# A change to a kernel

A Trainium2 kernel in Tile. Each change is traced through the code before it is run; then its result is given, and at the end why.

## The inputs

From the reference program:

~~~python
kernel_name = 'mk_gnn_ffn_d2_gnn_r16_4c6610'
~~~

The reference program's inputs, by name, type and shape:

~~~text
x: float32 [3125, 256]
src: int32 [103125]
dst: int32 [103125]
L0_gnn_W1: float32 [256, 256]
L0_gnn_al1: float32 [256]
L0_gnn_ar1: float32 [256]
L0_gnn_b1: float32 [256]
L0_gnn_W2: float32 [256, 256]
L0_gnn_al2: float32 [256]
L0_gnn_ar2: float32 [256]
L0_gnn_b2: float32 [256]
L0_gnn_W3: float32 [256, 256]
L0_gnn_al3: float32 [256]
L0_gnn_ar3: float32 [256]
L0_gnn_b3: float32 [256]
L0_ffn_gate_w: float32 [256, 16]
L0_ffn_gate_b: float32 [16]
L0_ffn_w1: float32 [16, 256, 512]
L0_ffn_w2: float32 [16, 256, 512]
L0_ffn_w3: float32 [16, 512, 256]
L1_gnn_W: float32 [256, 256]
L1_gnn_M: float32 [256, 256]
L1_ffn_W1: float32 [256, 1024]
L1_ffn_b1: float32 [1024]
L1_ffn_Wg: float32 [1024, 8]
L1_ffn_bg: float32 [8]
L1_ffn_Wd: float32 [8, 1024, 256]
L1_ffn_bd: float32 [8, 256]
~~~

## The kernel

This version passes the check below. Parts that the changes do not touch are left out, as marked.

~~~python
from contextlib import ExitStack
import math
import concourse.bass as bass
import concourse.tile as tile
from concourse import mybir
from concourse.bass import ds
from concourse.masks import make_identity
from concourse._compat import with_exitstack
F32 = mybir.dt.float32
F16 = mybir.dt.float16
BF16 = mybir.dt.bfloat16
I32 = mybir.dt.int32
# ... lines 13 to 19 left out
P = 128
N = 3125
NT = 25
# ... lines 23 to 119 left out
             tc.tile_pool(name="acc", bufs=1, space=PSUM) as ap_, \
# ... lines 121 to 129 left out
                    acc = ap_.tile([P, 4, 512], F32, name="acc")
# ... lines 131 to 194 left out
    ps = pp.tile([P, D], F32, name="ps_m")
# ... lines 196 to 206 left out
    at = wp.tile([P, n, e], F32, name="fm_at")
    nc.vector.tensor_tensor(at, p, m[:, :, None].to_broadcast([P, n, e]), op=OP.is_equal)
    places = iota[:, None, :].to_broadcast([P, n, e])
    nc.vector.tensor_tensor(at, at, places, op=OP.mult)
# ... lines 211 to 224 left out
def attention_layers(tc, x, ident, eps, ct, neg, src, dst, layers):
    nc = tc.nc
    with tc.tile_pool(name="gw", bufs=1) as cp, tc.tile_pool(name="gh", bufs=2) as hp:
# ... lines 228 to 250 left out
        with tc.tile_pool(name="gr", bufs=1) as rp, tc.tile_pool(name="gb", bufs=2) as bp, \
# ... lines 252 to 256 left out
            for i in range(3):
# ... lines 258 to 265 left out
                for b in range(NT):
# ... lines 267 to 280 left out
                    acc = op_.tile([P, D + 1], F32, name="acc")
# ... lines 282 to 304 left out
                    yT = wp.tile([P, KD, P], F32, name="yT")
                    nc.scalar.activation(yT, ps, AF.Relu)
                    project(nc, mp, h_next[:, b, :D], yT, ws[i + 1])
# ... lines 308 to 310 left out
def expert_layer(tc, x, xnT, iota, gate_w, gate_b, w1, w2, w3):
    nc = tc.nc
    with tc.tile_pool(name="e1", bufs=1) as cp, tc.tile_pool(name="ew", bufs=2) as ep, \
         tc.tile_pool(name="eh", bufs=2) as hp, tc.tile_pool(name="es", bufs=3) as sp:
# ... lines 315 to 453 left out
EACH = 3
SHARE = P // 2
SUBS = NX0 * (CAP0 - EACH * P) // SHARE
# ... lines 457 to 469 left out
    before = cp.tile([P, P], BF16, name="before")
    nc.gpsimd.memset(before, 1.0)
    nc.gpsimd.affine_select(before, before, pattern=[[1, P]], compare_op=OP.is_gt, fill=0.0, base=0,
                            channel_multiplier=-1)
# ... lines 474 to 479 left out
def keep_warm(nc, ps, held, rows, times):
    for _ in range(times):
        nc.tensor.matmul(ps, held, rows, start=True, stop=True)
# ... lines 483 to 491 left out
class Router:
# ... lines 493 to 496 left out
        self.before, self.every = count
# ... lines 498 to 530 left out
        tiles = range(t0, t0 + n)
# ... lines 532 to 616 left out
    def finish(self, cp, pp, over):
# ... lines 618 to 637 left out
        slot = cp.tile([1, SUBS], F32, name="more_slot")
        nc.gpsimd.iota(slot, pattern=[[1, SUBS]], base=0, channel_multiplier=0, allow_small_or_imprecise_dtypes=True)
        last = cp.tile([1, SUBS], F32, name="more_last")
        nc.gpsimd.iota(last, pattern=[[0, SUBS // 2], [SHARE, 2]], base=NX0 * NP, channel_multiplier=0,
# ... lines 642 to 651 left out
        nc.vector.tensor_tensor(slot, slot, skip, op=OP.subtract)
        nc.vector.tensor_scalar(slot, slot, float(SHARE), float(EACH * P), op0=OP.mult, op1=OP.add)
        nc.vector.scalar_tensor_tensor(slot, expert, float(NP), slot, op0=OP.mult, op1=OP.add)
        nc.vector.tensor_tensor(table[:, 1], slot, last, op=OP.min)
class FirstExpert:
    def __init__(self, tc, room, ident, rows, sums, w1, w2, w3):
# ... lines 658 to 661 left out
        parts = [KD * HID0, KD * HID0, nh * D, EACH * ROW0, KD * EACH * P, nh * EACH * P, EACH]
        at = [sum(parts[:k]) for k in range(len(parts) + 1)]
        a, b, o, xs, xsT, hid, who = (room[:, at[k]:at[k + 1]] for k in range(len(parts)))
# ... lines 665 to 678 left out
            ps = pp.tile([P, KD, P], F32, name="ps_m")
# ... lines 680 to 686 left out
            self.ps[j] = ap_.tile([P, 2, CHUNK], F32, name="acc")
# ... lines 688 to 690 left out
    def glu(self, j):
        nc, ps = self.nc, self.ps.pop(j)
# ... lines 693 to 696 left out
        ps = pp.tile([P, D], F32, name="ps_m")
# ... lines 698 to 706 left out
def routed_experts(tc, expert, big, room, ident, rows, sums, places, w1, w2, w3, load):
# ... lines 708 to 710 left out
    with tc.tile_pool(name="rw", bufs=3) as ep, tc.tile_pool(name="rx", bufs=2) as xp, \
         tc.tile_pool(name="rs", bufs=2) as sp, tc.tile_pool(name="ry", bufs=3) as yp, \
# ... lines 713 to 716 left out
        parts = [KD * HID0, KD * HID0, nh * D, nq * ROW0, KD * nq * P]
        at_1 = [sum(parts[:k]) for k in range(len(parts) + 1)]
# ... lines 719 to 778 left out
        def first_more(slot):
            xs = mp.tile([P, ROW0], F32, name="xs1")
            own = []
            for h, (a, b, o) in enumerate(places_of):
                k = 2 * slot + h
                e = nc.values_load(places[0:1, 0, k:k + 1], engines=(mybir.EngineType.SP,), min_val=0,
                                   max_val=NX0 - 1, skip_runtime_bounds_check_because="min with the last expert")
# ... lines 786 to 817 left out
        def second_more(slot, xs, hid, own):
            ps = po.tile([P, D], F32, name="ps_o")
            for j in range(nh):
                for half, _, _, o in own:
                    nc.tensor.matmul(ps[half], hid[:, j, half], o[:, j], start=(j == 0), stop=(j == nh - 1))
            for half, *_ in own:
# ... lines 824 to 835 left out
        for e in range(1, NX0):
# ... lines 837 to 844 left out
            second(e, xs, hid, o, (lambda: more.append(turn_more(*more.pop()))) if more else None)
            if more:
                second_more(*more.pop())
# ... lines 848 to 860 left out
def routed_top1(tc, big, x, xnT, ident, iota, count, weights, rows, out, over):
    nc = tc.nc
    before, every = count
    (a, b1, (g, fold), gb), (d, wd, bd) = weights
    nh = HID1 // P
    with tc.tile_pool(name="u1", bufs=1) as cp:
# ... lines 867 to 884 left out
        rest = cp.tile([1, 1], I32, name="rest")
        end = cp.tile([1, 4, 2 * NX1], F32, name="end")
        nc.vector.memset(end, 0.0)
        last = cp.tile([1, 4, 2 * NX1], F32, name="last")
        nc.vector.memset(last, 0.0)
        with tc.tile_pool(name="uh", bufs=2) as hp, tc.tile_pool(name="uw", bufs=2) as wp, \
# ... lines 891 to 959 left out
            whole = cp.tile([1, NX1], F32, name="n_whole")
            nc.vector.tensor_copy(whole, ni)
# ... lines 962 to 966 left out
            slot = cp.tile([1, SLOTS], F32, name="slot")
# ... lines 968 to 983 left out
            nc.vector.scalar_tensor_tensor(own, whole, float(P), total, op0=OP.mult, op1=OP.is_lt)
            nc.vector.tensor_copy(last[:, 0, NX1:], own)
            for j in range(3):
                nc.vector.tensor_tensor(last[:, j + 1, NX1:], last[:, j, NX1:], last[:, j, NX1 - (1 << j):-(1 << j)],
                                        op=OP.add)
            last = last[:, 3, NX1:]
            many = cp.tile([1, 2], F32, name="many")
            nc.vector.tensor_scalar(many[:, 0:1], end[:, NX1 - 1:], float(USUAL), None, op0=OP.is_gt)
            nc.vector.tensor_scalar(many[:, 1:2], last[:, NX1 - 1:], float(2 * USUAL_PAIRS), None, op0=OP.is_gt)
            nc.vector.tensor_tensor(rest, many[:, 0:1], many[:, 1:2], op=OP.max)
# ... lines 994 to 997 left out
            nc.vector.tensor_tensor(which, last[:, None, :].to_broadcast([1, 2 * PAIRS, NX1]),
                                    order[:, :, None].to_broadcast([1, 2 * PAIRS, NX1]), op=OP.is_equal)
            nc.vector.tensor_tensor(which, which, own[:, None, :].to_broadcast([1, 2 * PAIRS, NX1]), op=OP.mult)
            nc.vector.tensor_scalar(whole, whole, float(P), -float(NX1 * NP), op0=OP.mult, op1=OP.add)
            nc.vector.tensor_tensor(whole, whole, first[0:1], op=OP.add)
            of = cp.tile([1, 2 * PAIRS, NX1], F32, name="of")
            at = cp.tile([1, 2 * PAIRS], F32, name="at")
            for row, by in ((1, whole), (0, iota[0:1])):
# ... lines 1006 to 1009 left out
        blocks = [block(big, ROW).rearrange("p t d -> p (t d)") for _ in range(2)]
        def slots(which, pairs, pools):
            xp, sp, tp, po = pools
            whole = slice(0, P)
# ... lines 1014 to 1025 left out
                    out=out, out_offset=bass.IndirectOffsetOnAxis(ap=who, axis=0), in_=y, in_offset=None,
                    bounds_check=N - 1, oob_is_err=False))
            def halves(k):
                e = nc.values_load(ends[0:1, 0, k:k + 1], engines=(mybir.EngineType.SP,), min_val=0,
                                   max_val=NX1 - 1, skip_runtime_bounds_check_because="min with the last expert")
                to = blocks[k // 3 % 2][:, k % 3 * nh * D:(k % 3 + 1) * nh * D].rearrange("p (j f) -> p j f", f=D)
                nc.sync.dma_start(to, wd[ds(e, 1)].rearrange("o (k p) f -> p (o k) f", p=P))
                return e, to
            ready = None
            loaded = {}
            for s, of, parts in [(s, table, [whole]) for s in which] + \
                    [(2 * s, ends, [slice(0, SHARE), slice(SHARE, P)]) for s in pairs]:
                hs = xp.tile([P, ROW1], F32, name="hs")
                bias = xp.tile([P, D], F32, name="bias")
                own = []
                soon = [k for k in range(2 * pairs[0], 2 * pairs[-1] + 2) if k not in loaded]
                if of is table and s >= LATER and s % 2 == 0 and soon:
                    loaded[soon[0]] = halves(soon[0])
                for k, part in enumerate(parts):
                    rs = part.stop - part.start
                    if of is ends:
                        e, to = loaded.get(s + k) or halves(s + k)
                        own.append((part, lambda j, to=to: to[:, j]))
                    else:
                        e = nc.values_load(of[0:1, 0, s:s + 1], engines=(mybir.EngineType.PE, mybir.EngineType.SP),
                                           min_val=0, max_val=NX1 - 1,
                                           skip_runtime_bounds_check_because="min with the last expert")
                        own.append((part, lambda j, e=e: d[:, ds(e, 1), j, :].rearrange("p o f -> p (o f)")))
                    at = nc.values_load(of[0:1, 1, s + k:s + k + 1], engines=(mybir.EngineType.SP,), min_val=0,
                                        max_val=NX1 * NP, skip_runtime_bounds_check_because="min with the spare tile")
                    for c, n in ((0, ROW1),) if s or of is ends else ((0, HID1 // 2), (HID1 // 2, ROW1 - HID1 // 2)):
                        nc.sync.dma_start(hs[part, c:c + n], rows[ds(at, rs), c:c + n])
                    nc.sync.dma_start(bias[part], bd[ds(e, 1), :].to_broadcast([rs, D]))
                hsT = xp.tile([P, nh, P], F32, name="hsT")
                for h in range(0, nh, 4):
                    ps = tp.tile([P, 4, P], F32, name="ps_cols")
                    for j in range(4):
                        nc.tensor.transpose(ps[:, j], hs[:, (h + j) * P:(h + j + 1) * P], ident)
                    nc.scalar.copy(hsT[:, h:h + 4], ps)
                if ready:
                    multiply(*ready)
                ready = hs, hsT, bias, own
            multiply(*ready)
        def pools(stack, bufs):
            return [stack.enter_context(tc.tile_pool(name=name, bufs=b, **kw)) for name, b, kw in (
                ("vx", min(4, bufs), {}), ("vs", bufs, {}), ("vpt", min(4, bufs), dict(space=PSUM)),
                ("vpo", min(3, bufs), dict(space=PSUM)))]
        with ExitStack() as stack:
            slots(range(USUAL), range(USUAL_PAIRS), pools(stack, 6))
        more = nc.values_load(rest[0:1, 0:1], min_val=0, max_val=1, skip_runtime_bounds_check_because="0 or 1")
        with tc.If(more > 0), ExitStack() as stack:
            slots(range(USUAL, SLOTS), range(USUAL_PAIRS, PAIRS), pools(stack, 2))
PAIR = 2 * P
GROUPS = [(c, min(PAIR, N - c)) for c in range(0, N, PAIR)]
LIMIT = 60.0
WARM = 24
FIND = [(0, 2), (1, 12), (3, 4), (4, 16)]
FINISH = [(0, 20), (2, 16), (4, 4), (5, 16)]
PARTS_OF = [(a, c, n) for a, (c, n) in enumerate(GROUPS)]
LATE = 3
LAST_PARTS = PARTS_OF[:10] + PARTS_OF[12:] + PARTS_OF[10:11] + [(11, 11 * PAIR + q, P) for q in (0, P)]
TERMS = 18
EARLIER = 16
EARLY = 8
# ... lines 1090 to 1095 stand in the diff
SLOTS_OF = [(FEW, HEAVY)] + [(t, OWN) for t in range(FEW)]
BATCH_OF = 4
BATCHES_OF = [(t, k, min(BATCH_OF, n - k)) for t, n in SLOTS_OF for k in range(0, n, BATCH_OF)]
RING = 5
LANDED = 19.0
FETCH = 11
BEGIN = 0
RANK = [(5, 0), (5, 4), (5, 6), (5, 9), (5, 14), (5, 17), (6, 8)]
EVERY = 1.31
STEP, LAST_STEP = 0.976, 0.25
HELD = 64.0
def attention_weights(tc, cp, one, layers, i, behind=None):
    nc = tc.nc
    w, al, ar, b = layers[i]
    we = cp.tile([P, KD, D + 2], F32, name="we")
    at = cp.tile([P, 2, D], F32, name="wa")
    bt = cp.tile([P, D], F32, name="wb")
    if behind is not None:
        for to in (we[:, 0], at[:, 0], at[:, 1], bt):
            nc.gpsimd.tensor_copy(to[:, 0:1], behind)
    nc.sync.dma_start(at[:, 0], spread(al, D))
    nc.sync.dma_start(at[:, 1], spread(ar, D))
    nc.sync.dma_start(we[:, :, :D], w.rearrange("(k p) f -> p k f", p=P))
    def products(behind=None):
        nc.sync.dma_start(bt, spread(b, D))
        junk = one.tile([P, D], F32, name="wjunk")
        if behind is not None:
            nc.vector.tensor_copy(junk[:, 0:1], behind)
        for k in range(KD):
            for j in range(2):
                nc.vector.scalar_tensor_tensor(junk, we[:, k, :D], 1.0, at[:, j], op0=OP.mult, op1=OP.mult,
                                               accum_out=we[:, k, D + j:D + j + 1])
    return we, bt, products
def counts_of(counts, a):
    n = PAIR if a < len(GROUPS) - 1 else 64
    return counts[:, a * NT * PAIR:a * NT * PAIR + NT * n].rearrange("p (s d) -> p s d", d=n)
def block(big, d=D):
    return big.tile([P, NT * ROW], F32, name="big")[:, :NT * d].rearrange("p (t d) -> p t d", d=d)
class Sources:
    def __init__(self, tc, big, small):
        self.nc = tc.nc
        self.h = block(big, ROW)
        self.rho = self.h[:, :, D + 1]
        self.lr = small.tile([P, 2, NT], F32, name="lr")
        for to in (self.h[:, NT - 1], self.lr[:, :, NT - 1]):
            self.nc.gpsimd.memset(to, 0.0)
    def put(self, pp, t, r, xTs, w, at=()):
        self.keep(t, r, self.multiply(pp, r, xTs, w, at))
    def multiply(self, pp, r, xTs, w, at=()):
        nc, pss = self.nc, []
        for i, xT in enumerate(xTs):
            ps = at[i] if i < len(at) else pp.tile([P, D + 2], F32, name="ps_m")
            for k in range(KD):
                nc.tensor.matmul(ps[:r], xT[:, k], w[:, k], start=(k == 0), stop=(k == KD - 1))
            pss.append(ps)
        return pss
    def keep(self, t, r, pss):
        nc, n = self.nc, len(pss)
        for i, ps in enumerate(pss):
            nc.vector.tensor_scalar(self.lr[:r, :, t + i], ps[:r, D:], -HELD, HELD, op0=OP.max, op1=OP.min)
        nc.scalar.activation(self.h[:r, t:t + n, D], self.lr[:r, 0, t:t + n], AF.Exp, scale=0.2)
        nc.scalar.activation(self.rho[:r, t:t + n], self.lr[:r, 0, t:t + n], AF.Exp, scale=0.8)
        for i, ps in enumerate(pss):
            nc.scalar.activation(self.h[:r, t + i, :D], ps[:r, :D], AF.Copy, scale=self.h[:r, t + i, D:D + 1])
def dense_attention(tc, dram, counts, x_in, big, ident, eps, layers, src, dst, rows, high, make_router, over, count,
                    make_first, during):
    nc = tc.nc
    with tc.tile_pool(name="dw", bufs=1) as cp, tc.tile_pool(name="dwl", bufs=2) as wl, \
         tc.tile_pool(name="dsm", bufs=2) as small:
        top = cp.tile([P, 4], F32, name="top")
        x = block(big)
        with tc.tile_pool(name="dp", bufs=6) as pmp, tc.tile_pool(name="ds", bufs=2) as sp, \
             tc.tile_pool(name="dpa", bufs=2, space=PSUM) as ap_, \
             tc.tile_pool(name="dpm", bufs=2, space=PSUM) as pp:
# ... lines 1170 to 1180 left out
            steps = apart.rank(pp, counter.iota_s)
            prepare = {(2, 20): apart.bounds}
            prepare.update({at: lambda: next(steps, None) for at in RANK})
            pairs = [range(-(-c // (BATCH * WIN)), -(-(c + n) // (BATCH * WIN))) for c, n in GROUPS]
# ... lines 1185 to 1198 left out
            turned = ap_.tile([P, 2, CHUNK], F32, name="acc")
            made = ap_.tile([P, 2, CHUNK], F32, name="acc")
            for _ in range(WARM):
                nc.tensor.matmul(turned[:PP, 0, :4 * PP], locator.less[:locator.rows, 0],
                                 locator.less[:locator.rows, 0:4].rearrange("p q w -> p (q w)"), start=True, stop=True)
            def turn(a):
                c, n = GROUPS[a]
                xTs = []
                for j, q in enumerate(range(0, n, P)):
# ... lines 1208 to 1214 left out
                    xT = sp.tile([P, KD, P], F32, name=f"yT{j}")
# ... lines 1216 to 1224 left out
            for a, (c, n) in enumerate(GROUPS):
                pairs_now = [ahead.pop(0) for _ in range(min(1, len(ahead)) if 2 * a >= EARLY else 0)]
                for pair in pairs_now:
                    counter.make(pair, 0)
                while stats and len(stats) > (NT - EARLY) * (EARLY // 2 - a - 2) // (EARLY // 2 - 1):
                    statistics(stats.pop(0), 1)
# ... lines 1231 to 1233 left out
                later = turn(a + 1) if a + 1 < len(GROUPS) else None
                now.put(pp, c // P, min(P, n), xTs, we, [made[:, a % 2, :D + 2]])
                xTs = later
                for pair in pairs_now:
                    counter.add(kp, pair)
            def terms(now, part):
                c, n = part[1:3]
                ps = pp.tile([P, PAIR], F32, name="ps_m")
                for q in range(0, n, P):
                    nc.tensor.transpose(ps[:, q:q + P], now.lr[:, 1, (c + q) // P:(c + q) // P + 1].to_broadcast([P, P]),
                                        ident)
                tau = sp.tile([P, PAIR], F32, name="tau")
                nc.scalar.activation(tau[:, :n], ps[:, :n], AF.Exp, scale=-0.8)
                return tau
            def onward_steps(at, y, t, r, name, nxt, w, save):
                held = {}
                def turn():
                    ps = pp.tile([P, KD, P], F32, name="ps_m")
                    for k in range(KD):
                        nc.tensor.transpose(ps[:, k, :r], y()[:r, k * P:(k + 1) * P], ident[:r, :r])
                    yT = held["yT"] = sp.tile([P, KD, P], F32, name=name)
                    nc.scalar.activation(yT[:, :, :r], ps[:, :, :r], AF.Relu)
                def multiply():
                    ps, = nxt.multiply(pp, r, [held["yT"][:, :, :r]], w)
                    raw = raws[0].tile([P, D + 2], F32, name="raw", bufs=2)
                    nc.scalar.copy(raw[:r], ps[:r])
                    held["ps"] = [raw]
                def keep():
                    nxt.keep(t, r, held["ps"])
                    if save:
                        save.save(nxt, t, r)
                return [(at, turn), (at + 1, multiply), (at + 4, keep)]
            third = ExitStack()
            later = []
            tau_next = None
            now_step = [0]
            raws, soon = [None], []
            fills = []
            for i in range(3):
                last = i == 2
                bt_i = bt
                if last:
                    wp = third.enter_context(tc.tile_pool(name="ro", bufs=2))
                    rp = third.enter_context(tc.tile_pool(name="ror", bufs=4))
                    zp = third.enter_context(tc.tile_pool(name="rop", bufs=1, space=PSUM))
                    router = make_router(third.enter_context(tc.tile_pool(name="roc", bufs=1)))
                    expert = make_first(block(big, ROW).rearrange("p t d -> p (t d)"))
                    nxt, we_n = None, None
                else:
                    nxt = Sources(tc, big, small)
                    we_n, bt, products = attention_weights(tc, wl, cp, layers, i + 1, now.rho[:, NT - 1:])
                    products()
                apart_now, now_apart = i == 1, []
                if apart_now:
                    hold = ExitStack()
                    hp = hold.enter_context(tc.tile_pool(name="hp", bufs=1))
                    raws[0] = hp
                    hq = hold.enter_context(tc.tile_pool(name="hq", bufs=1, space=PSUM))
                    def finished(t, acc, b=bt_i, nxt=nxt, w=we_n):
                        col = hp.tile([P, 1], F32, name="apart_col", bufs=2)
                        nc.vector.tensor_scalar(col, acc[:, D:], 1e-30, None, op0=OP.max)
                        nc.vector.reciprocal(col, col)
                        nc.vector.scalar_tensor_tensor(acc[:, :D], acc[:, :D], col, b, op0=OP.mult, op1=OP.add)
                        soon.extend(onward_steps(now_step[0] + 1, lambda: acc, t, P, "yT1", nxt, w, None))
                    now_apart += apart.events(finished)
# ... lines 1299 to 1305 stand in the diff
                    short = bool(following) and following[0][2] <= P // 2
                    edges = counts_of(counts, a)
                    if c > GROUPS[a][0]:
                        edges = edges[:, :, c - GROUPS[a][0]:]
                    ahead = list(pairs[a + 1]) if i == 0 and a + 1 < len(GROUPS) else []
                    ready = []
                    tau = tau_next or terms(now, parts[here])
                    acc = ap_.tile([P, 2, CHUNK], F32, name="acc")
                    rest = []
                    if last:
                        for q, t, r in tiles:
                            xi = sp.tile([P, D], F32, name=f"y{q // P}")
                            nc.sync.dma_start(xi[:r], x_in[t * P:t * P + r])
# ... lines 1319 to 1325 stand in the diff
                            else:
                                tau_next = None if last else terms(nxt, PARTS_OF[0 if apart_now else APART])
                        if i == 0 and (a, s) in FINISH:
                            locator.finish(FINISH.index((a, s)) + 1, pp)
                        if i == 0 and (a, s) in FIND:
                            locator.find(FIND.index((a, s)) + 1, kp, tau[:, 0:1])
                        later.sort(key=lambda e: e[0])
                        while later and later[0][0] <= s:
                            later.pop(0)[1]()
                        if n <= P // 2:
                            if s % SOME == 0:
                                m = min(SOME, NT - s)
                                few = sp.tile([P, SOME, n], F32, name="few")
                                nc.vector.tensor_tensor(few[:, :m], tau[:, None, :n].to_broadcast([P, m, n]),
                                                        now.rho[:, s:s + m, None].to_broadcast([P, m, n]), op=OP.max)
                                nc.vector.tensor_tensor(few[:, :m], few[:, :m], edges[:, s:s + m, :n], op=OP.mult)
                            at = s % 2 * (P // 2)
                            nc.tensor.matmul(acc[at:at + n, 0, :D + 1], few[:, s % SOME], now.h[:, s, :D + 1], start=(s < 2),
                                             stop=(s >= NT - 2))
                        else:
                            of = (s + FEW) % NT if last and a == 0 else s
                            pm = pmp.tile([P, PAIR], F32, name="pm")
                            nc.vector.scalar_tensor_tensor(pm[:, :n], tau[:, :n], now.rho[:, of:of + 1],
                                                           edges[:, of, :n], op0=OP.max, op1=OP.mult)
                            for j, (q, t, r) in enumerate(tiles):
                                nc.tensor.matmul(acc[:r, j, :D + 1], pm[:, q:q + r], now.h[:, of, :D + 1], start=(s == 0),
                                                 stop=(s == NT - 1))
                        if last and (a, s) == (2, 0):
                            during(expert.a[:, 0, 0:1])
                        while ready and ready[0][0] <= s:
                            counter.add(kp, ready.pop(0)[1])
                        if i == 0 and (a, s) in prepare:
                            prepare[a, s]()
                        if apart_now and (a, s) == (APART, BEGIN):
                            apart.begin(hp, hq, pp, now.lr)
                        if apart_now and (a, s) == (APART, FETCH):
                            for b in range(RING):
                                apart.fetch(b)
                        while soon and soon[0][0] <= now_step[0]:
                            soon.pop(0)[1]()
                        while now_apart and now_apart[0][0] <= now_step[0]:
                            now_apart.pop(0)[1]()
                        if s == 2 and fills:
                            for e in empties:
                                nc.gpsimd.tensor_scalar(e, tau[:, 0:1], 0.0, None, op0=OP.mult)
                        if s % 8 == 2 and fills:
                            fills.pop(0)()
                        if ahead and s % 3 == 0:
                            counter.make(ahead[0], ACT_OH, tau[:, 0:1] if a == 0 and s < 6 else None)
                            ready.append((s + 2, ahead.pop(0)))
                    if last:
                        y_out = wl.tile([P, KD, D + 2], F32, name="we")[:, :, :D]
                        if n <= P // 2:
                            nc.gpsimd.memset(y_out[:, 0], 0.0)
                    def divide(tiles=tiles, acc=acc, rest=rest, b=bt_i, last=last, y_out=y_out if last else None):
                        col = sp.tile([P, 2], F32, name="col")
                        nt, r0 = len(tiles), tiles[0][2]
                        weight = acc[:r0, :nt, D]
                        if r0 <= P // 2:
                            both = sp.tile([P, D], F32, name="y1")
                            nc.scalar.copy(both[:r0], acc[P // 2:P // 2 + r0, 0, :D])
                            nc.scalar.copy(col[:r0, 1:], acc[P // 2:P // 2 + r0, 0, D:D + 1])
                            nc.vector.tensor_tensor(both[:r0], acc[:r0, 0, :D], both[:r0], op=OP.add)
                            nc.vector.tensor_tensor(col[:r0, 1:], weight, col[:r0, 1:], op=OP.add)
                            weight, acc = col[:r0, 1:], both[:, None]
                        nc.vector.tensor_scalar(col[:r0, :nt], weight, 1e-30, None, op0=OP.max)
                        nc.vector.reciprocal(col[:r0, :nt], col[:r0, :nt])
                        for j, (q, t, r) in enumerate(tiles):
                            if last:
                                to, add = y_out[:r, j], rest[j][:r]
                            else:
                                y = sp.tile([P, D], F32, name=f"y{j}")
                                rest.append(y)
                                to, add = y[:r], b[:r]
                            nc.vector.scalar_tensor_tensor(to, acc[:r, j, :D], col[:r, j:j + 1], add, op0=OP.mult,
                                                           op1=OP.add)
                    later = [(at - NT, what) for at, what in later]
                    sooner = 2 if short else 5 if i == 0 and a == len(GROUPS) - 1 else 0
                    if last and following:
                        norm, gate, choose, send, again = router.group(wp, rp, zp, y_out, tiles[0][1], len(tiles),
                                                                before_last=len(parts) - here == 2)
                        more = NT if short else 0
                        if len(parts) - here == 2:
                            sooner = 4
                        later += [(8 - sooner, divide), (9 - sooner + more, norm), (11 - sooner + more, gate),
                                  (14 - sooner + more, choose), (14 - sooner + more, send)]
                        if len(parts) - here == LATE + 1:
                            later += [(14, lambda: router.reserve(zp)), (14, lambda: expert.load(router.scatters))]
                        if len(parts) - here == 2:
                            later.append((16, lambda: expert.turn(pp)))
                    elif last:
                        norm, gate, choose, send, again = router.group(wp, rp, zp, y_out, tiles[0][1], len(tiles), apart=True)
                    else:
                        later.append((8 - sooner, divide))
                    for j, (q, t, r) in enumerate(tiles if not last else []):
                        def onward(j=j, t=t, r=r, rest=rest, nxt=nxt, w=we_n, save=(i == 0)):
                            ps = pp.tile([P, KD, P], F32, name="ps_m")
                            for k in range(KD):
                                nc.tensor.transpose(ps[:, k, :r], rest[j][:r, k * P:(k + 1) * P], ident[:r, :r])
                            yT = sp.tile([P, KD, P], F32, name=f"yT{j}")
                            nc.scalar.activation(yT[:, :, :r], ps[:, :, :r], AF.Relu)
# ... lines 1427 to 1434 stand in the diff
                    if i == 0 and a == 1:
                        fills, empties = spare_rows(tc, cp, *rows)
                if i == 0:
# ... lines 1438 to 1445 stand in the diff
                nc.vector.tensor_reduce(top[:, i:i + 1], now.lr, AX.XY, OP.max, apply_absolute_value=True)
                now = nxt
            for _, what in later:
                what()
            def between():
                expert.first(ap_, 1, 0)
                expert.glu(0)
                again()
                table(nc, wp, expert.hid[:, 0, 0:1], AF.Exp)
            with tc.manual_schedule():
                divide()
                expert.first(ap_, 0, 0)
                expert.first(ap_, 0, 1)
                norm()
                gate(between)
                expert.first(ap_, 1, 1)
                expert.first(ap_, 2, 0)
                expert.first(ap_, 2, 1)
                choose()
                send()
                finish = router.finish(wp, zp, over)
                next(finish)
                expert.glu(1)
                expert.first(ap_, 3, 0)
                expert.first(ap_, 3, 1)
                expert.glu(2)
                next(finish)
                expert.glu(3)
                for _ in finish:
                    pass
                for q in range(EACH):
                    expert.second(pp, q)
            ps = pp.tile([4, P], F32, name="ps_m")
            nc.tensor.transpose(ps, top, ident)
            most = cp.tile([4, 1], F32, name="most")
            nc.vector.tensor_reduce(most, ps, AX.X, OP.max)
            ps = pp.tile([1, 4], F32, name="ps_m")
            nc.tensor.transpose(ps, most, ident[:4, :4])
            nc.vector.tensor_reduce(high, ps, AX.X, OP.max)
            third.close()
    expert.rows_sent = router.scatters
    return expert
def normalised(nc, wp, pp, x, t0, n, xnT, ident, eps):
    mv = wp.tile([P, n, 2], F32, name="n_mv")
    for i in range(n):
        st = wp.tile([P, 6], F32, name="n_st")
        nc.vector.bn_stats(st, x[:, t0 + i])
        nc.vector.bn_aggr(mv[:, i], st)
    rstd = wp.tile([P, n], F32, name="n_rstd")
    nc.scalar.activation(rstd, mv[:, :, 1], AF.Sqrt, bias=eps)
    nc.vector.reciprocal(rstd, rstd)
    for i in range(n):
        xn = wp.tile([P, D], F32, name="n_xn")
        nc.vector.tensor_scalar(xn, x[:, t0 + i], mv[:, i, 0:1], rstd[:, i:i + 1], op0=OP.subtract, op1=OP.mult)
        ps = pp.tile([P, KD, P], F32, name="ps_n")
        for k in range(KD):
            nc.tensor.transpose(ps[:, k], xn[:, k * P:(k + 1) * P], ident)
        nc.scalar.copy(xnT[:, :, (t0 + i) * P:(t0 + i + 1) * P], ps)
def dense_sum(tc, x, xnT, counts, ws, wm, ident, eps, total):
    nc = tc.nc
    with tc.tile_pool(name="s1", bufs=1) as cp, tc.tile_pool(name="sb", bufs=4) as bp, \
         tc.tile_pool(name="sy", bufs=2) as yp, \
         tc.tile_pool(name="spm", bufs=2, space=PSUM) as mp, tc.tile_pool(name="spo", bufs=2, space=PSUM) as po, \
         tc.tile_pool(name="spt", bufs=2, space=PSUM) as tp:
        seen = cp.tile([P, NT * len(GROUPS)], F32, name="seen")
# ... lines 1511 to 1514 left out
                ps = mp.tile([P, D], F32, name="ps_m")
# ... lines 1516 to 1519 left out
        later = []
        for a, (c, n) in enumerate(GROUPS):
# ... lines 1522 to 1524 left out
            acc = po.tile([P, 2, 2, D], F32, name="acc")
            for s in range(NT):
                if later and s == 8:
                    later.pop()()
# ... lines 1529 to 1544 left out
            later.append(back)
        later.pop()()
# ... lines 1547 to 1550 left out
        ps = mp.tile([1, 1], F32, name="ps_m")
# ... lines 1552 to 1582 left out
WIN = 5
# ... lines 1584 to 1589 left out
ER = 25
NR = E // ER
RE = 11 * ER
NHEAD = 33
# ... lines 1594 to 1598 left out
class Locator:
    def __init__(self, tc, cp, dram, src, dst, ident, room):
# ... lines 1601 to 1609 left out
        whole = self.take(NHEAD * ER, I32)
        nc.scalar.dma_start(whole[:rows], dst.rearrange("(p e) -> p e", p=rows))
# ... lines 1612 to 1621 left out
        nc.vector.tensor_scalar(head[:rows], whole[:rows].rearrange("p (q e) -> p q e", e=ER)[:, :, 0],
# ... lines 1623 to 1628 left out
        self.edges = [self.take(2 * RE, I32).rearrange("p (u e) -> p u e", u=2) for _ in range(PARTS)]
        self.work = [self.take(P * TW, F32) for _ in range(3)]
        self.whole = [self.take(P * TW, I32) for _ in range(2)]
# ... lines 1632 to 1665 left out
        at = self.used
        self.used += -(-size // 4) * 4
        return self.room[:, at:at + size].bitcast(dtype)
    def finish(self, j, pp, behind=None):
        nc, n = self.nc, P * TW
        rel, held, low = (w[:PW] for w in self.work)
        part, high = (w[:PW] for w in self.whole)
# ... lines 1673 to 1681 left out
        nc.vector.tensor_tensor(held, held, rel, op=OP.is_equal)
        nc.vector.scalar_tensor_tensor(rel, high, float(WIN), rel, op0=OP.mult, op1=OP.add)
        nc.vector.scalar_tensor_tensor(rel, rel, 1.0, held, op0=OP.add, op1=OP.mult)
        w0 = j * PW
        for of, to in ((low, self.low), (rel, self.key)):
            ps = pp.tile([P, TW, P], F32, name="ps_m")
# ... lines 1688 to 1695 left out
class Counter:
    def __init__(self, tc, cp, op, at, counts):
# ... lines 1698 to 1706 left out
        end = GROUPS[-1][1]
        nc.gpsimd.memset(counts_of(counts, len(GROUPS) - 1)[:, :, end:end + end % 2], 0.0)
    def make(self, batch, act, behind=None):
        nc, op = self.nc, self.op
        tiles = TW * min(BATCH, N // WIN - batch * BATCH)
# ... lines 1712 to 1721 left out
        for to, iota, of, i in ((ohk, self.iota_k, self.key, 0), (ohs, self.iota_s, self.low, act)):
# ... lines 1723 to 1729 left out
    def add(self, pp, batch):
        nc = self.nc
        ohs, ohk = self.made.pop(batch)
# ... lines 1733 to 1741 left out
    def keep(self, acc, d0, m):
        nc, end = self.nc, d0 + m * WIN
        cut = min(end, (d0 // PAIR + 1) * PAIR)
        whole, part = divmod(cut - d0, WIN)
        to = counts_of(self.counts, d0 // PAIR)
        if whole:
            nc.scalar.copy(to[:, :, d0 % PAIR:d0 % PAIR + whole * WIN].rearrange("p s (u d) -> p u s d", u=whole),
                           acc[:, :whole])
        if part:
            nc.scalar.copy(to[:, :, PAIR - part:PAIR], acc[:, whole, :, :part])
        if cut < end:
            over = counts_of(self.counts, d0 // PAIR + 1)
            rest = (WIN - part) % WIN
            if rest:
                nc.scalar.copy(over[:, :, :rest], acc[:, whole, :, part:])
            after = m - whole - (1 if rest else 0)
            if after:
                nc.scalar.copy(over[:, :, rest:rest + after * WIN].rearrange("p s (u d) -> p u s d", u=after),
                               acc[:, m - after:m])
class Apart:
    def __init__(self, tc, cp, dram, locator, before, every, ident, top):
        nc = self.nc = tc.nc
        self.cp, self.dram, self.locator, self.ident, self.top = cp, dram, locator, ident, top
        self.before, self.every = before, every
        self.ends = cp.tile([P, FEW + 1, 2], F32, name="ends")
        self.key = cp.tile([P, FEW], F32, name="heavy_key")
        self.width = sum(n for _, n in SLOTS_OF)
# ... lines 1769 to 1772 left out
    def bounds(self):
        nc, at, w = self.nc, self.locator, slice(0, PW)
        rel, junk = (at.take(RE, F32) for _ in range(2))
# ... lines 1776 to 1798 left out
        ps = pp.tile([P, FEW], F32, name="ps_m")
        nc.tensor.matmul(ps, self.before, heavy, start=True, stop=False)
# ... lines 1801 to 1812 left out
        yield from self.collect(pp, numbers)
    def hots(self, to):
        for t in range(FEW):
            self.nc.vector.tensor_scalar(to[:, t], self.numbers, self.key[:, t:t + 1], None, op0=OP.is_equal)
    def collect(self, pp, numbers):
        nc, small = self.nc, self.small
        self.numbers = numbers
        self.hots(self.hot)
        rest = small[:, :2 * FEW].rearrange("p (t u) -> p t u", u=2)
        nc.vector.tensor_scalar(rest[:, :, 0], self.ends[:, :FEW, 0], float(OWN), None, op0=OP.add)
        nc.vector.tensor_scalar(rest[:, :, 1], self.ends[:, :FEW, 1], -float(OWN), None, op0=OP.add)
        yield
        ps = pp.tile([P, 2], F32, name="ps_m")
        for t in range(FEW):
            nc.tensor.matmul(ps, self.hot[:, t], rest[:, t], start=(t == 0), stop=(t == FEW - 1))
        yield
        nc.vector.tensor_copy(self.ends[:, FEW], ps)
        at = small[:, 8:8 + FEW + 1].bitcast(I32)
        nc.vector.tensor_copy(at, self.ends[:, :, 0])
        c = 0
        for t, n in SLOTS_OF:
            nc.gpsimd.indirect_dma_start(
                out=self.who[:, c:c + n], out_offset=None, in_=self.locator.padded.rearrange("(e o) -> e o", o=1),
                in_offset=bass.IndirectOffsetOnAxis(ap=at[:, t:t + 1], axis=0), bounds_check=E, oob_is_err=False)
            c += n
        yield
        nc.vector.tensor_scalar(self.who, self.who, 0, N - 1, op0=OP.max, op1=OP.min)
    def begin(self, hp, hq, pp, lr):
        nc = self.nc
        self.hp, self.hq = hp, hq
        numbers = hp.tile([P, P], F32, name="numbers")
        nc.gpsimd.iota(numbers, pattern=[[1, P]], base=0, channel_multiplier=0, allow_small_or_imprecise_dtypes=True)
        self.numbers = numbers
        hot = hp.tile([P, BATCH_OF, ROW], F32, name="apart_row", bufs=RING)
        hot = hot.rearrange("p j f -> p (j f)")[:, :FEW * P].rearrange("p (t j) -> p t j", j=P)
        self.hots(hot)
        self.back = hp.tile([P, FEW, P], F32, name="hotT")
        ps = pp.tile([P, FEW, P], F32, name="ps_m")
        for t in range(FEW):
            nc.tensor.transpose(ps[:, t], hot[:, t], self.ident)
        nc.scalar.copy(self.back, ps)
        self.tau = hp.tile([P, FEW + 1], F32, name="apart_tau")
        nc.scalar.activation(self.tau[:, :FEW], lr[:, 1, :FEW], AF.Exp, scale=-0.8)
        ps = pp.tile([P, 1], F32, name="ps_m")
        for t in range(FEW):
            nc.tensor.matmul(ps, hot[:, t], self.tau[:, t:t + 1], start=(t == 0), stop=(t == FEW - 1))
        nc.scalar.copy(self.tau[:, FEW:], ps)
        self.real = hp.tile([P, self.width], F32, name="apart_real")
        c = 0
        for t, n in SLOTS_OF:
            nc.vector.tensor_scalar(self.real[:, c:c + n], numbers[:, :n], self.ends[:, t, 1:2], None, op0=OP.is_lt)
            c += n
        self.ring = {}
    def fetch(self, b):
        nc = self.nc
        row = self.hp.tile([P, BATCH_OF, ROW], F32, name="apart_row", bufs=RING)
        q = sum(m for _, _, m in BATCHES_OF[:b])
        for j in range(BATCHES_OF[b][2]):
            nc.gpsimd.indirect_dma_start(
                out=row[:, j], out_offset=None, in_=self.table[:, :],
                in_offset=bass.IndirectOffsetOnAxis(ap=self.who[:, q + j:q + j + 1], axis=0))
        self.ring[b] = row
    def events(self, finished):
# ... lines 1876 to 1883 stand in the diff
            nc.vector.scalar_tensor_tensor(co[:, :m], row[:, :m, D + 1], self.tau[:, t:t + 1], self.real[:, q:q + m],
                                           op0=OP.max, op1=OP.mult)
        def slot(j, first):
            row, co = state["row"], state["co"]
            if first:
                state["acc"] = self.hp.tile([P, D + 1], F32, name="apart_acc", bufs=2)
                nc.vector.tensor_scalar(state["acc"], row[:, j, :D + 1], co[:, j:j + 1], None, op0=OP.mult)
            else:
                nc.vector.scalar_tensor_tensor(state["acc"], row[:, j, :D + 1], co[:, j:j + 1], state["acc"],
                                               op0=OP.mult, op1=OP.add)
        def expand(t):
            ps = state["ps"] = self.hq.tile([P, D + 1], F32, name="apart_ps")
            nc.tensor.matmul(ps, self.back[:, t], state["heavy"], start=True, stop=True)
        def gather(t):
            acc = state["acc"]
            nc.vector.tensor_tensor(acc, acc, state["ps"], op=OP.add)
            finished(t, acc)
        q = 0
        for b, (t, k, m) in enumerate(BATCHES_OF):
            made.append((at(q + m), lambda b=b, t=t, q=q, m=m: batch(b, t, q, m)))
            for j in range(m):
                made.append((at(q + m + j), lambda j=j, first=(k + j == 0): slot(j, first)))
            if b + RING < len(BATCHES_OF):
                made.append((at(q + m + m - 1), lambda b=b: self.fetch(b + RING)))
            if t < FEW and k == 20:
                made.append((at(q + m + m - 1), lambda t=t: expand(t)))
            q += m
            if k + m == dict(SLOTS_OF)[t]:
                if t == FEW:
                    made.append((at(q + m - 1), lambda: state.update(heavy=state["acc"])))
                else:
                    made.append((at(q + m - 1), lambda t=t: gather(t)))
        return made
def spare_rows(tc, cp, rows0, rows1):
    nc = tc.nc
    empty0 = cp.tile([P, CAP0 // P, ROW0], F32, name="empty0")
    nc.gpsimd.memset(empty0, 0.0)
    nc.gpsimd.iota(empty0[:, :, D], pattern=[[P, CAP0 // P]], base=SPARE, channel_multiplier=1,
                   allow_small_or_imprecise_dtypes=True)
    empty1 = cp.tile([P, ROW1], F32, name="empty1")
    nc.gpsimd.memset(empty1, 0.0)
    nc.gpsimd.iota(empty1[:, HID1 + D:HID1 + D + 1], pattern=[[0, 1]], base=SPARE, channel_multiplier=1,
                   allow_small_or_imprecise_dtypes=True)
    to = [(rows0[e * NP:e * NP + CAP0].rearrange("(q p) f -> p q f", p=P), empty0) for e in range(NX0)]
    for e in range(NX1):
        for h in (0, CAP1 // 2):
            to.append((rows1[e * NP + h:e * NP + h + CAP1 // 2].rearrange("(q p) f -> p q f", p=P),
                       empty1[:, None, :].to_broadcast([P, CAP1 // 2 // P, ROW1])))
    to.append((rows1[NX1 * NP:], empty1))
    to.append((rows0[NX0 * NP:], empty0[:, 0]))
    return [lambda o=o, i=i: nc.sync.dma_start(o, i) for o, i in to], [empty0[:, 0, 0:1], empty1[:, 0:1]]
@with_exitstack
def routed(ctx: ExitStack, tc: tile.TileContext, i: dict, out: bass.AP, over):
    nc = tc.nc
    const = ctx.enter_context(tc.tile_pool(name="const", bufs=1))
    dram = ctx.enter_context(tc.tile_pool(name="dram", bufs=1, space=DRAM))
    ident, eps, iota = constants(tc, const)
    count = counters(tc, const)
    rows0 = dram.tile([NX0 * NP + P, ROW0], F32, name="rows0")
    rows = dram.tile([NX1 * NP + P, ROW1], F32, name="rows1")
    sums = dram.tile([NP + CAP0, D], F32, name="sums0")
    layers = [[i[f"L0_gnn_{n}{j}"] for n in ("W", "al", "ar", "b")] for j in (1, 2, 3)]
    big = ctx.enter_context(tc.tile_pool(name="big", bufs=2))
    early = ctx.enter_context(tc.tile_pool(name="early", bufs=1))
    more = early.tile([1, 3, SUBS], I32, name="more")
    with tc.tile_pool(name="counts", bufs=1) as kp:
        counts = kp.tile([P, NT * ((len(GROUPS) - 1) * PAIR + 64)], U8, name="counts")
# ... lines 1951 to 1958 left out
        with tc.tile_pool(name="s0", bufs=1) as sp:
# ... lines 1960 to 2040 left out
~~~

## The check

Each version is built for the chip and then run in the instruction-level simulator with its race detector on. The run must end, and the outputs must be finite and agree with the reference within bounds. A version can fail by a data race, a semaphore race, a deadlock, NaN or inf, wrong values, a read of memory that it has not written, or a refusal by the build. The simulator fills memory that was never written with NaN and refuses most reads of bytes that still belong to an earlier tile. Tile gives a tile its slot at its first write; tiles of one tag take their slots in the order in which the code first writes them, while other ready work may be reordered; a deadlock over slots is found when the kernel is built.

## Change 1, to the kernel above

~~~diff
--- before.py
+++ after.py
@@ -1090,6 +1090,7 @@
 SOME = 6
 ROW = D + 2
 APART = 2
+NEXT_PARTS = PARTS_OF[APART:11] + PARTS_OF[12:] + PARTS_OF[11:12]
 FEW = 2 * APART
 OWN = 38
 HEAVY = 20
@@ -1299,7 +1300,7 @@
                 order = ExitStack()
                 if apart_now:
                     order.enter_context(tc.manual_schedule())
-                parts = LAST_PARTS if last else PARTS_OF[APART:] if apart_now else PARTS_OF
+                parts = LAST_PARTS if last else NEXT_PARTS if apart_now else PARTS_OF
                 for here, (a, c, n) in enumerate(parts):
                     tiles = [(q, (c + q) // P, min(P, n - q)) for q in range(0, n, P)]
                     following = parts[here + 1:here + 2]
@@ -1319,7 +1320,7 @@
                             nc.gpsimd.tensor_tensor(xi[:r], xi[:r], bt_i[:r], op=OP.add)
                             rest.append(xi)
                     for s in range(NT):
-                        now_step[0] = (a - APART) * NT + s
+                        now_step[0] = here * NT + s
                         if s == (EARLIER if apart_now else TERMS):
                             if following:
                                 tau_next = terms(now, following[0])
@@ -1427,8 +1428,8 @@
                             nxt.put(pp, t, r, [yT[:, :, :r]], w)
                             if save:
                                 apart.save(nxt, t, r)
-                        if a < len(GROUPS) - 1 if apart_now else sooner == 5:
-                            later += onward_steps(10 + 3 * j - sooner, lambda j=j, rest=rest: rest[j], t, r, f"yT{j}", nxt, we_n,
+                        if following if apart_now else sooner == 5:
+                            later += onward_steps((NT + 1 if apart_now and short else 10 - sooner) + 3 * j, lambda j=j, rest=rest: rest[j], t, r, f"yT{j}", nxt, we_n,
                                                   None if apart_now else apart)
                         else:
                             later.append((10 + 3 * j, onward))
@@ -1438,8 +1439,8 @@
                     first.close()
                 for _, what in now_apart:
                     what()
-                for _, what in soon:
-                    what()
+                while soon:
+                    soon.pop(0)[1]()
                 order.close()
                 if apart_now:
                     hold.close()
@@ -1876,8 +1877,13 @@
         nc, made = self.nc, []
         state = {}
         def at(q):
-            time, whole = LANDED + EVERY * q, STEP * NT * (len(GROUPS) - 1 - APART)
-            return math.ceil(time / STEP if time < whole else whole / STEP + (time - whole) / LAST_STEP)
+            time, steps = LANDED + EVERY * q, 0
+            for _, _, n in NEXT_PARTS:
+                step = STEP if n > P // 2 else LAST_STEP
+                if time < NT * step:
+                    break
+                time, steps = time - NT * step, steps + NT
+            return steps + math.ceil(time / step)
         def batch(b, t, q, m):
             row = state["row"] = self.ring.pop(b)
             co = state["co"] = self.hp.tile([P, BATCH_OF], F32, name="apart_co", bufs=2)
~~~

### Trace

1. The hunks, in order.
 - New `NEXT_PARTS`, a reordering of group tuples.
 - `parts` for layer i=1 uses it.
 - `now_step[0]` becomes `here * NT + s`, affecting when entries of `soon` and `now_apart` fire.
 - The branch choosing `onward_steps` tests `following`. Its start becomes `NT + 1` when the next part is short (tags y0/y1, yT0/yT1, raw, ps_m; Sources.h and lr).
 - The drain of `soon` pops entries.
 - `at(q)` walks `NEXT_PARTS`.

2. Order of parts. N=3125 and PAIR=256 give 13 groups, 0 to 12, the last with n = 3125-3072 = 53. `PARTS_OF[2:11]` is groups 2..10, then group 12, then group 11: 11 entries, the same set as `PARTS_OF[APART:]`. Layer 0's last part prefetches `terms(nxt, PARTS_OF[... APART])`, group 2, which is still `NEXT_PARTS[0]`. `PARTS_OF` and `APART` both precede the definition.

3. Step counter. For i=1, `here` runs 0..10, so steps run 0..274. Group 12 has steps 225..249 and group 11 has 250..274. For groups 2..10 the value equals the old `a - APART`. For i=0 `now_apart` and `soon` are empty, so nothing reads the counter.

4. `at(q)`. Nine full parts take 9 x 24.4 = 219.6 time units, group 12 takes 25 x 0.25 = 6.25, and group 11 takes 24.4, ending at 250.25.
 - First batch: q+m = 4, time 24.24 < 24.4, step ceil(24.84) = 25. Fetches were issued at (2, 11), step 11, so `self.ring` is filled.
 - Middle: tile t=1 gathers at at(97), time 146.07, five parts off leaves 24.07, step 125+25 = 150.
 - Last: total width is 20+4x38 = 172. The last batch has q=170, m=2, and the gather is at(173), time 245.63. Less 225.85 this leaves 19.78, step 250+21 = 271.
 `now_apart` is popped only from its front, so list order among batch, slot, expand and gather holds even where a short batch has an earlier time than its predecessor.

5. Does the last tile's work outlive its pool? Gather at 271 calls `finished`, which queues turn 272, multiply 273, keep 276. The first two run; 276 exceeds 274. The keep runs in `while soon: soon.pop(0)[1]()`, which precedes `order.close()` and `hold.close()`, so `raw` in hp is still held. Popping also empties `soon`, so layer 2, whose counter restarts at 0, does not replay it.

6. Delayed steps of group 10. There `short` is true and `sooner` = 2: divide at 6, j=0 at 26, 27, 30, j=1 at 29, 30, 33. During group 12 only the divide fires. After `at - NT` the rest fire in group 11 at steps 1, 2, 5 and 4, 5, 8. Could y0 or y1 be overwritten first? Group 12's divide has `sooner` = 0 and runs at step 8 of group 11, writing y0 and, for `both`, y1. Group 10's turns read y at steps 1 and 4, and the tags have room for the y tiles alive (ds pool, bufs=2). No later reader waits behind a write it blocks.

7. Group 12's own steps. `following` is group 11, so `onward_steps` fires at 10, 11, 14 in group 11, with r=53, all before hp closes. `raw[:53]` is written and `keep` reads `ps[:r]`, so only written bytes are read. The tail of h and lr at tile 24 was zeroed by `memset` in `Sources`.

8. raw has bufs=2. Group 10 multiplies at 252 and 255 and keeps at 255 and 258. `later` is sorted stably and j=0's keep was appended before j=1's multiply, so the 255 tie keeps first. Group 12 uses 261..264, and the apart tile 273 onward. For t=1, 152..155 precedes the regular 161. No three are alive together, so the manual order holds no slot cycle.

9. acc in PSUM, tag acc, bufs=2. Group 12 takes the second slot while group 10's waits for its divide at step 6 of group 12; group 11's first write is at 250, after that divide. Group 12's acc is divided at 258, and the next acc is layer 2's first. The short form starts at s=0 on partitions 0..52 and s=1 on 64..116, in separate quadrants. The Trainium skill's PSUM page makes the cleared region bank x quadrant, so neither start clears the other's bits. tau: group 11's is made at s=16 of group 12, when only group 12's is in use.

10. Prefetch for layer 2: at s=16 of group 11 (step 266), `terms(nxt, PARTS_OF[0])` reads lr of tiles 0 and 1. Tile 1's keep was near step 155, tile 0's earlier. Both are written.

11. Carry into layer 2. Group 11 has no following part, so the plain `onward` is queued at 10 and 13 with divide at 8; these carry tiles 22 and 23, not 24. They use `nxt` and `we_n` bound as defaults and no hp tile. Layer 2 group 0 takes `of = (s + FEW) % NT`: tile 22 at s=18, 23 at s=19, 24 at s=20, 0..3 from s=21. Every keep comes before its reader in program order, tile 3's included, drained in step 5. `terms` at s=18 for group 1 reads tiles 2 and 3, also written.

12. Slots there: layer 2's xi take y0 and y1 first, then group 11's divide takes the other slots, which onward frees at 10 and 13. Previously `both` held y1 at that point, so y1 now lives five steps longer. The xi of part 1 waits on readers already earlier in the code, not on itself. `y_out` (tag we) is first written for part 0 at the following part's divide, after the last read of `we_n` at 13.

13. Layers 0 and 2 of the altered branch: `sooner == 5` and `10 - sooner` evaluate as before since `apart_now` is false. The reduction into `top` reads `now.lr`, layer 1's own, complete already.

14. Weighing: no step left a fault. The riskiest access is the last apart tile's keep at step 276, past the loop; the popping drain before `hold.close()` closes it. Next is layer 2's read of tiles 22 and 23 at s=18 and 19, closed by onward at 10 and 13. The forecast is that the version passes.

Verdict before the run: it passes the check (chance of passing: 88 in 100).

### Result

The version passed the check. It also gave the right result on a Trainium2 chip.

## Why change 1 passed

A near version deadlocked:

~~~text
DeadlockException: Deadlock detected!
Tile big_10592 (needed by I-10620, InstDMACopy from kernel.py::742) is waiting for a slot of tag 'big' (without tag= or offset=, a tile's tag is its name) of pool 'big' (bufs=2); all of that tag's slots are held by big_5025, big_7503.
Tile y0_8345 (needed by I-8346, InstDMACopy from kernel.py::1319) is waiting for a slot of tag 'y0' (without tag= or offset=, a tile's tag is its name) of pool 'ds' (bufs=2); all of that tag's slots are held by y0_7876, y0_8124.
[cut]
~~~

From that version to this one:

~~~diff
--- before.py
+++ after.py
@@ -1440,6 +1440,6 @@
                 for _, what in now_apart:
                     what()
-                for _, what in soon:
-                    what()
+                while soon:
+                    soon.pop(0)[1]()
                 order.close()
                 if apart_now:
~~~

The fragile place is the last apart tile. With the new `at(q)`, its `gather` fires at step 271. `finished` then queues turn 272, multiply 273 and keep 276, while `here * NT + s` ends at 274 in layer 1. The keep is therefore left to the drain before `hold.close()`. `soon.pop(0)[1]()` both runs and removes it.

The near version's `for _, what in soon` ran it but left it queued. Layer 2 has 14 parts, so its counter reaches 349 and passes 276 at `here` = 11, s = 1. There the stale `keep` runs again. It reads `raw`, a tile of the closed pool `hp`, and writes tile 3 of the `Sources` that layer 2 is using.

The message reports waits for `y0` and `big` slots and is cut, so the full cycle is not shown. Likely the late read delays the release of `hp` space that layer 2's pools reuse, so layer 2 waits on work queued behind itself.

The kernel before the change had the same `for` loop. There the gather came at 257 and the keep at 262, inside the loop, so `soon` was empty at the drain. The deciding rule comes from the code: a queued callback, once run, must be removed from its list if a restarted counter reads that list again. The near fault arises in the build.

The trace in hindsight. Step 5 decided it: keep at 276 against a last step of 274, run before `hold.close()`, and removed so that layer 2 "does not replay it". That is exactly the line by which the near version differs. The pass settles for the build and simulator the doubts on `raw`, `y0`/`y1` and `acc` slots in steps 6, 8, 9 and 12. The chip run gave the right result as well. The trace did not work out where a replay would fall, which is step 276 in layer 2, whose last step is 349.

To carry over. When a change retimes queued callbacks so that some outlive their loop, check that the final drain removes each entry it runs and precedes the closing of the pools it reads, since a restarted counter can fire leftovers again.
